# A change to a kernel

A Trainium2 kernel in raw Bass. Each change is traced through the code before it is run; then its result is given, and at the end why.

## The inputs

The reference program's inputs, by name, type and shape:

~~~text
x: float32 [3125, 160]
src: int32 [103125]
dst: int32 [103125]
edge_attr_4: float32 [103125, 4]
edge_attr_64: float32 [103125, 64]
node_vec1: float32 [3125, 1]
L0_gnn_lin1_ws: float32 [64, 64]
L0_gnn_lin1_wv: float32 [32, 32]
L0_gnn_fc_w1: float32 [64, 64]
L0_gnn_fc_w2: float32 [64, 224]
L0_gnn_sc_ws: float32 [64, 96]
L0_gnn_sc_wv: float32 [32, 32]
L0_gnn_lin2_ws: float32 [96, 96]
L0_gnn_lin2_wv: float32 [128, 32]
L1_gnn_W1: float32 [64, 64]
L1_gnn_W2: float32 [32, 64]
L1_gnn_W3: float32 [64, 32]
L1_gnn_W4: float32 [32, 32]
L1_gnn_W5: float32 [32, 32]
L1_gnn_Ws: float32 [64, 64]
L1_gnn_Wv: float32 [32, 32]
~~~

## The kernel

This version passes the check below. Parts that the changes do not touch are left out, as marked.

~~~python
import numpy as np
from contextlib import ExitStack
import concourse.bass as bass
# ... lines 4 to 9 stand in the diff
RMAX = bass.bass_isa.ReduceOp.max
P = 128
N = 3125
E = 103125
NT = -(-N // P)
NPAD = NT * P
S_CH, V_CH = 64, 32
VC = 3 * V_CH
D = S_CH + VC
W_N = 2 * S_CH + 3 * V_CH
S_OUT = 96
PRE = S_OUT + VC
TILES = 7
CHUNKS = ((0, 4), (4, 7))
GROUP = TILES * P
UNROLL = 4
GROUPS = -(-E // GROUP)
ITERS = GROUPS // UNROLL
assert GROUPS == ITERS * UNROLL
E_PAD = GROUPS * GROUP
REAL = -(-E // P) - (GROUPS - 1) * TILES
SHORT = tuple(tuple(u == UNROLL - 1 and REAL <= a for a, b in CHUNKS) for u in range(UNROLL))
TOP, LOW = (0, 1, 4, 5), (2, 3, 6)
HID = len(TOP) * P
HALVES = 2
PAIR = UNROLL // HALVES
WIN = 32
ACC_W = NPAD + WIN
EPS = 1e-5
BLOCKS = 14
MSG = BLOCKS * WIN
# ... lines 41 to 46 left out
ROWS = (S_OUT, D // 2)
PLANES_OF = (((1, 3, 4), tuple(range(PLANES[0]))), (tuple(range(PLANES[1])),) * 2)
BATCH = 5
ROOT_AT = (2, 7, 12, 17)
ROOTS = (0, 18, NT)
# ... lines 52 to 60 stand in the diff
assert LEAD == PERIOD - 1
ROW_TILES = (2, 2)
# ... lines 63 to 66 left out
RAW = TILES + CHUNKS[0][1]
RAW_SLOTS = 4
# ... lines 69 to 71 left out
def build(nc, x, node_vec, x_node, src_idx, src_rows0, src_rows1, src_by_row, node_id, dst_idx, edge_sh, edge_feat, ident, iota, lin_sc, lin_sc_scale,
          fc1, fc2, big0, big0_scale, l1_pair, l1_pair_scale, l1_out, l1_out_scale, out):
    table = [nc.dram_tensor(f"node_table_{l}", (NPAD, D), F32, kind="Internal").ap() for l in range(2)]
# ... lines 75 to 79 left out
    with ctx:
        def sb(name, shape, dt=F32):
            return ctx.enter_context(nc.sbuf_tensor(name, shape, dt))
        def ps(name, shape):
# ... lines 84 to 102 stand in the diff
        span = sb("span", [1, GROUPS])
        place = sb("place", [1, GROUPS])
        place_i = sb("place_i", [1, GROUPS], I32)
        turns_f = sb("turns_f", [1, 1])
        turns_i = sb("turns_i", [1, 3], I32)
# ... lines 108 to 110 left out
        warm = sb("warm", [P, 1])
        ident_sb = sb("ident_sb", [P, P])
# ... lines 113 to 119 stand in the diff
        raw_var = sb("raw_var", [P, RAW, 2])
        raw_k = sb("raw_k", [P, RAW])
# ... lines 122 to 132 left out
        shift = sb("shift", [P, NT])
        sig = sb("sig", [P, 4, S_OUT])
        val = sb("val", [P, 4, D])
        g = sb("g", [P, UNROLL * TILES + 2, D])
# ... lines 137 to 148 stand in the diff
        big0_k = prod[:, 0, :, :].rearrange("p t c -> p (t c)")[:, 0:PLANES[0] * PRE].rearrange("p (m c) -> p m c", c=PRE)
        w_ps = ps("w_ps", [P, 2, 4, 256])
        banks = w_ps[:].rearrange("p h t c -> p (h t c)").rearrange("p (b c) -> p b c", c=512)
        hid_ps = ps("hid_ps", [P, HID])
        sums = ps("sums", [P, 2, 512])
        mixed = ps("mixed", [P, 512])
# ... lines 155 to 160 stand in the diff
        x_in = [sem(f"x_in{b}") for b in range(len(batches))]
        dst_in = sem("dst_in")
# ... lines 163 to 225 left out
        h1_ready = sem("h1_ready")
        h1_by_dve = sem("h1_by_dve")
        scaled = sem("scaled")
        rows1_out = sem("rows1_out")
        added = sem("added")
        weights_ready = sem("weights_ready")
# ... lines 232 to 237 stand in the diff
        pieces = [range(*ends) for ends in PIECES]
        by_dve = [tiles for tiles in pieces if tiles[0] >= BY_ACT]
        thirds = [range(t, min(t + THIRD, NT)) for t in range(0, NT, THIRD)]
# ... lines 241 to 247 stand in the diff
            for t in tiles:
                last = nc.vector.bn_stats(stats[:, t, :], X[:, t, :])
            last.then_inc(stats_done, 1)
            dve.wait_ge(stats_done, n + 1)
            for t in tiles:
                last = nc.vector.bn_aggr(mean_var[:, t, :], stats[:, t, :])
            last.then_inc(var_done, 1)
# ... lines 255 to 526 left out
        def edge_layer(layer):
# ... lines 528 to 533 left out
            gathered = [[sem(L + f"gathered{u}{h}") for h in range(len(CHUNKS))] for u in range(UNROLL)]
            hid_done = sem(L + "hid_done")
            silu_done = sem(L + "silu_done")
            w_done = sem(L + "w_done")
            prod_done = sem(L + "prod_done")
            hot_done = sem(L + "hot_done")
            sel_done = sem(L + "sel_done")
            agg_done = sem(L + "agg_done")
            turn_done = sem(L + "turn_done")
            lin2_done = sem(L + "lin2_done")
            lin2_copied = sem(L + "lin2_copied")
            acc_done = sem(L + "acc_done")
            gather_begun = sem(L + "gather_begun")
# ... lines 547 to 575 stand in the diff
                total = eng.value_load(turns_i[0:1, 2:3], min_val=1, max_val=-(-N // WIN))
                return eng.Fori(0, total)
            def pass_over(eng, r):
                end = eng.snap(GROUPS * r + GROUPS)
                eng.wait_ge(acc_done, end)
                eng.sem_inc(pass_left, 1)
# ... lines 582 to 602 left out
            def slot(p, u, j):
                if u == UNROLL - 1 and j >= CHUNKS[1][0] and 0 <= p < ROW_TILES[layer]:
                    n = j - CHUNKS[1][0]
                    return (UNROLL * TILES - 3 + 2 * n) if p == 0 else (UNROLL * TILES - 2 + n)
                return u * TILES + j
            def by_row_at(p, u, j):
                return j == TILES - 1 and u == UNROLL - 1 and 0 <= p < ROW_TILES[layer]
# ... lines 610 to 619 left out
            def begin_rows(eng, i, f, e, again):
                if again:
                    eng.wait_ge(prod_done if own_weights else agg_done, eng.snap((2 if own_weights else 1) * UNROLL * f))
                eng.wait_ge(by_row_in[layer][i], eng.snap(16 * e + 16))
                eng.sem_inc(pass_left, 1)
            def sync(sp):
# ... lines 626 to 628 left out
                with passes(sp) as r:
                    q = sp.snap(ITERS * r)
                    sp.wait_ge((rows_out, rows1_out)[layer], 16 * (len(HEAD_PIECES), len(pieces))[layer])
                    sp.sem_inc(pass_left, 1)
# ... lines 633 to 635 left out
                    with sp.Fori(1, PERIODS) as k:
                        e = sp.snap(PERIODS * r + k)
                        for part in range(PERIOD):
                            it = sp.snap(PERIOD * k + part)
# ... lines 640 to 646 stand in the diff
                                sp.dma_start(g[:, 0:RAW, :].rearrange("p t c -> p (t c)"), first_rows).then_inc(first_landed, 16)
                                sp.wait_ge(first_landed, sp.snap(16 * r + 16))
                                sp.sem_inc(first_back, 1)
# ... lines 650 to 656 left out
                    sp.wait_ge(named_in[layer], end)
                    rows_end(sp, 0, r)
            def rows_end(eng, i, r):
                eng.wait_ge(by_row_in[layer][i], eng.snap(16 * PERIODS * r + 16 * (PERIODS + 1)))
                eng.sem_inc(pass_left, 1)
            def sync_turn(sp, f, it, part, e, k):
                a, b = sum(PARTS[:part]), sum(PARTS[:part + 1])
                some = a + (b - a) // 4
# ... lines 665 to 671 stand in the diff
                if part == PERIOD - 1:
                    load_by_row(sp, 0, k + 1)
            def more_feat(sp, f, it, h):
                if own_weights:
                    used = sp.snap(UNROLL * f + (h + 1) * PAIR)
                    sp.wait_ge(hid_done, used)
                    if isinstance(it, int):
# ... lines 679 to 687 stand in the diff
                brought = own_weights and u * TILES + CHUNKS[h][1] <= RAW
                if brought and isinstance(it, int) and it == 0:
                    eng.wait_ge(first_ready, u * TILES + CHUNKS[h][1])
                    eng.wait_ge(first_back, eng.snap(pass_of[eng] + 1))
                    return
                turns = eng.snap((ITERS - 1) * pass_of[eng] + it) if SHORT[u][h] or brought else f
                eng.wait_ge(gathered[u][h], ours * turns + (0 if brought else ours))
            def gpsimd(pool):
                def gather(f, it, u):
                    skip = max(0, min(RAW - u * TILES, TILES)) if own_weights and it == 0 else 0
                    if skip == TILES:
                        return
                    if own_weights and it == 1 and u == 0:
                        pool.wait_ge(first_out, 16)
                    if it:
                        used = pool.snap((2 if own_weights else 1) * (UNROLL * f + (u + 1 - UNROLL)))
# ... lines 704 to 719 stand in the diff
                    pool.sem_inc(gather_begun, 1)
                    for it in range(ITERS):
                        f = pool.snap(q + it)
                        for u in range(UNROLL):
                            gather(f, it, u)
                    if own_weights:
                        for h, (a, b) in enumerate(RAW_SETS):
                            pool.wait_ge(raw_in[h], 16 * (b - a))
                        nc.gpsimd.tensor_tensor(pool_sb[:, 1:2], pool_sb[:, 0:1], pool_sb[:, 0:1], ALU.add).then_inc(pool_set, 1)
                        pool.wait_ge(pool_set, pool.snap(r + 2))
                        pool.sem_inc(pool_seen, 1)
                    pass_over(pool, r)
            def scalar(act):
                def silu(f, o, s):
                    act.wait_ge(hid_done, UNROLL * f + (o + 1))
                    if s is None or s >= 2:
                        act.wait_ge(w_done, 2 * UNROLL * f + (2 * o - 2))
                    nc.scalar.activation(hid[:, o % 2, :], hid_ps[:], ACT.Silu,
                                         scale=float(S_CH) ** -0.5).then_inc(silu_done, 1)
# ... lines 739 to 753 stand in the diff
                    part = (p + 1) % PERIOD
                    tile = e if part else e + 1
                    n = part * UNROLL + o
                    shares = SHARES[layer]
# ... lines 758 to 763 left out
                def stage(f, it, o, s, p, e, k):
                    if own_weights:
                        if s == GROUPS - 1:
# ... lines 767 to 781 stand in the diff
                        if s is None or s + 1 < GROUPS:
                            silu(f, o + 1, None if s is None else s + 1)
                    if o % UNROLL == own_weights and (s is None or s >= UNROLL):
                        copy(f, 1 if o >= UNROLL else 0)
                    row_part(f, it, o, s, p, e, k)
                if ROW_TILES[layer] == 2:
                    load_by_row(act, 1, 0)
                with passes(act) as r:
                    stages(act, r, stage, GROUPS + 2)
                    if ROW_TILES[layer] == 2:
                        rows_end(act, 1, r)
            def vector(dve):
                def select(f, it, o, s):
                    if s is None or s >= 2:
                        dve.wait_ge(agg_done, UNROLL * f + (o - 1))
# ... lines 797 to 800 left out
                    nc.vector.tensor_tensor(hot[:, 0:n, :], steps.unsqueeze(1).to_broadcast([P, n, WIN]),
                                            rel[:, at].unsqueeze(2).to_broadcast([P, n, WIN]),
                                            ALU.is_equal).then_inc(hot_done, 1)
                    dve.wait_ge(hot_done, UNROLL * f + (o + 1))
                    nc.vector.tensor_tensor(sel[:, o % 2, 0:n, :].rearrange("p t (k n) -> p t k n", k=4),
# ... lines 806 to 831 stand in the diff
                    b = min(b, tiles_of(s))
                    n = b - a
                    w = w_ps[:, h, 0:n, :]
                    at = [slot(p, u, j) for j in range(a, b)]
# ... lines 836 to 857 left out
                def turn(f, o, s):
                    dve.wait_ge(agg_done, UNROLL * f + (o + 1))
                    if o % UNROLL == 0 and s != 0:
                        dve.wait_ge(lin2_done, f)
                    nc.vector.transpose(turned_all[:, o % UNROLL, 0:planes, :].rearrange("p c n -> p (c n)"),
                                        sums[:, o % 2, 0:width]).then_inc(turn_done, 1)
                def accumulate(f, it, some, end):
                    at = it if end else it - 1
                    bases = [dve.value_load(place_i[0:1, bass.ds(UNROLL * at + o, 1)], min_val=0, max_val=NPAD) for o in some]
                    for o, base in zip(some, bases):
# ... lines 868 to 872 left out
                        nc.vector.tensor_tensor(to, to, lin_out[:, :, o * WIN:(o + 1) * WIN], ALU.add).then_inc(acc_done, 1)
                def stage(f, it, o, s, p, e, k):
                    if s == 0:
                        dve.wait_ge(node_id_in, 16)
                        if own_weights:
                            dve.wait_ge(named_in[layer], 16 * f + 16)
# ... lines 879 to 889 stand in the diff
                            products(f, it, o, 0, s, p, e)
                            if tiles_of(s) == TILES:
                                products(f, it, o, 1, s, p, e)
                            if o == UNROLL - 1 and s != GROUPS - 1:
                                if s == GROUPS - 1 - UNROLL:
                                    dve.wait_ge(named_in[layer], 16 * f + 32)
# ... lines 896 to 904 stand in the diff
                    if o >= UNROLL:
                        if o == UNROLL + 1:
                            accumulate(f, it, range(UNROLL), 1)
                    elif o >= 2 and (s is None or UNROLL <= s < GROUPS - 2):
# ... lines 909 to 915 left out
            def tensor(pe):
# ... lines 917 to 924 left out
                def edge_weights(f, o, h, s):
                    if h == 0:
                        pe.wait_ge(silu_done, UNROLL * f + (o + 1))
                    if s is None or s >= 1:
                        pe.wait_ge(prod_done, 2 * UNROLL * f + (2 * o + h - 1))
                    a, b = CHUNKS[h]
                    for j in range(2):
                        for part, k in ((TOP, 0), (LOW, 1)):
                            if 2 * h + j < len(part) and part[2 * h + j] < tiles_of(s):
                                at = slice(k * S_CH, (k + 1) * S_CH)
                                last = nc.tensor.matmul(w_ps[:, h, part[2 * h + j] - a, 0:W_N],
                                                        hid[at, o % 2, (2 * h + j) * P:(2 * h + j + 1) * P], fc2_sb[at, :],
                                                        tile_position=(k * S_CH, 0), start=True, stop=True)
                    last.then_inc(w_done, 1 if tiles_of(s) == TILES else 2)
                def aggregate(f, it, o, s, p, e):
                    n = tiles_of(s)
# ... lines 941 to 947 stand in the diff
                    for j in range(n):
                        if not own_weights and j in (a for a, b in CHUNKS):
# ... lines 950 to 957 stand in the diff
                        if own_weights:
                            for k in range(4):
                                c, step = PLANE_AT[k]
                                at = slice(k * WIN, (k + 1) * WIN)
                                row = prod[:, o % 2, j, c * WIN:c * WIN + step * width]
                                row = row.rearrange("p (m s n) -> p m s n", s=step, n=WIN)[:, :, 0, :]
                                last = nc.tensor.matmul(sums[at, o % 2, 0:width].rearrange("p (m n) -> p m n", n=WIN),
                                                        sel[:, o % 2, j, at], row,
                                                        tile_position=(0, k * WIN), **first_last)
                        else:
# ... lines 968 to 979 stand in the diff
                    pe.wait_ge(turn_done, UNROLL * f + UNROLL * end)
                    for r in range(2):
                        of = PLANES_OF[layer][r]
                        for m in of:
                            last = nc.tensor.matmul(lin_ps[:, r, :].rearrange("p (u n) -> p u n", n=WIN),
                                                    big[:, m, r * rows_of:(r + 1) * rows_of], turned_all[:, :, m, :],
                                                    start=(m == of[0]), stop=(m == of[-1]))
                    last.then_inc(lin2_done, 1)
                def stage(f, it, o, s, p, e, k):
# ... lines 989 to 1000 stand in the diff
                        if s == 0:
                            hidden(f, 0, 0)
                        if s is None or s < GROUPS:
# ... lines 1004 to 1023 left out
        def tensor_mid(pe):
# ... lines 1025 to 1033 left out
            for m in range(PLANES[1]):
# ... lines 1035 to 1039 left out
                last.then_inc(comp_done, 1)
            pe.wait_ge(comp_copied, PLANES[1])
        def scalar_mid(act):
# ... lines 1043 to 1049 left out
            for t in range(NT):
                gate(t)
            root(act, parts[0], 0, var1_step, root1_done)
            act.wait_ge(norm1_ready, 1)
# ... lines 1054 to 1059 stand in the diff
                nc.scalar.activation(big1_sb[:, m, :], banks[:, m % BANKS, 0:D], ACT.Copy).then_inc(comp_copied, 1)
        def vector_mid(dve):
            n = 0
            for t in range(NT + 2):
# ... lines 1064 to 1078 left out
                if u >= 0:
                    dve.wait_ge(x_ready, u + 1)
                    last = nc.vector.bn_stats(stats[:, u, :], X[:, u, :])
                    if u == parts[n][-1]:
# ... lines 1083 to 1086 left out
                        last.then_inc(var1_step, 1)
                        n += 1
            n = 0
            for i, own in enumerate(by_dve):
# ... lines 1091 to 1094 left out
                for u in own:
                    last = nc.vector.tensor_scalar(H[:, u, :], X[:, u, :], rstd[:, u:u + 1], shift[:, u:u + 1], ALU.mult, ALU.add)
                last.then_inc(scaled, 1)
                dve.wait_ge(scaled, i + 1)
                at = slice(own[0], own[-1] + 1)
                nc.vector.tensor_scalar(H[:, at, :], H[:, at, :], 0.0, None, ALU.max).then_inc(h1_by_dve, 1)
            assert n == len(parts)
            dve.wait_ge(h1_by_dve, len(by_dve))
# ... lines 1103 to 1119 stand in the diff
                    sp.wait_ge(h1_ready, tiles[-1] + 1)
                else:
                    sp.wait_ge(h1_by_dve, by_dve.index(tiles) + 1)
                sp.dma_start(table_v[1][:, at, :], H[:, at, :]).then_inc(rows1_out, 16)
        def tensor_tail(pe):
            for b, tiles in enumerate(thirds):
                if b >= BANKS:
                    pe.wait_ge(y_ready, b - BANKS + 1)
                for t in tiles:
                    for r in range(2):
                        c = (t - tiles[0]) * D + r * ROWS[1]
                        last = nc.tensor.transpose(banks[:, b % BANKS, c:c + ROWS[1]], acc[1][:, r, t * P:(t + 1) * P],
                                                   ident_sb[0:ROWS[1], 0:ROWS[1]])
                last.then_inc(node1_done, 1)
# ... lines 1134 to 1192 left out
    def put(k, at, half, to, weights):
        full[k, at[half], :, to] = weights
# ... lines 1195 to 1198 left out
        a, b, own = (i + 1) % 3, (i + 2) % 3, slice(S_OUT + i, PRE, 3)
# ... lines 1200 to 1252 left out
def kernel(x, src, dst, edge_attr_4, edge_attr_64, node_vec1, L0_gnn_lin1_ws, L0_gnn_lin1_wv, L0_gnn_fc_w1,
# ... lines 1254 to 1262 left out
    e_src, e_dst, e_sh = pad(src, E_PAD), pad(dst, E_PAD, "edge"), pad(edge_attr_4, E_PAD)
    by_tile = pad(edge_attr_64, E_PAD).reshape(GROUPS, TILES, P, S_CH).transpose(0, 3, 1, 2)
    feat = np.zeros((GROUPS, 2, S_CH, len(TOP), P), np.float32)
    feat[:, 0] = by_tile[:, :, TOP]
    feat[:, 1, :, 0:len(LOW)] = by_tile[:, :, LOW]
    feat = feat.reshape(GROUPS // PAIR, PAIR, P, HID).transpose(0, 2, 1, 3).reshape(GROUPS // PAIR, P, PAIR * HID)
# ... lines 1269 to 1278 left out
    k_v = 64.0 ** -0.5 * 16.0 ** -0.5 * 128.0 ** -0.5
    ks = np.concatenate([_ones(k_s, 64, 96), _ones(k_s * 3.0 ** -0.5, 32, 96)])
# ... lines 1281 to 1288 stand in the diff
        "x": pad(x, NPAD),
# ... lines 1290 to 1297 stand in the diff
        "edge_sh": by_edge(e_sh),
        "edge_feat": np.ascontiguousarray(feat),
        "ident": np.eye(P, dtype=np.float32),
        "iota": np.tile(np.arange(WIN, dtype=np.float32), (P, 1)),
# ... lines 1302 to 1320 left out
~~~

## The check

Each version is built for the chip and then run in the instruction-level simulator with its race detector on. The run must end, and the outputs must be finite and agree with the reference within bounds. A version can fail by a data race, a semaphore race, a deadlock, NaN or inf, wrong values, a read of memory that it has not written, or a refusal by the build. The simulator fills memory that was never written with NaN and refuses most reads of bytes that still belong to an earlier tile.

## Change 1, to the kernel above

~~~diff
--- before.py
+++ after.py
@@ -4,6 +4,7 @@
 from concourse import mybir
 F32 = mybir.dt.float32
 I32 = mybir.dt.int32
+F32R = mybir.dt.float32r
 ALU = mybir.AluOpType
 ACT = mybir.ActivationFunctionType
 AXX = mybir.AxisListType.X
@@ -52,9 +53,14 @@
 BY_ACT = 12
 PIECES = ((0, 2), (BY_ACT, 15), (2, 5), (15, 18), (5, 8), (18, 22), (8, BY_ACT), (22, NT))
 THIRD = 3
-PICKED = ((2,), (0, 2))
-MORE_AT = ((), (0,1,2))
-PICK_ROWS = ((2,), (0, 1, 2))
+PICKED0 = 2
+PICKS = ((0, 6), (1, 5), (1, 6), (2, 6), (3, 5))
+MATCH_OF = (0, 1, 2, 0, 1)
+BANK_OF = (0, 1, 2, 3, 1)
+NP = len(PICKS)
+EARLY = 3
+LAST_OF = [max((k for k in range(i) if MATCH_OF[k] == MATCH_OF[i]), default=max(k for k in range(NP) if MATCH_OF[k] == MATCH_OF[i]) - NP) - i for i in range(NP)]
+PICK_ROWS = (1, NP)
 PERIOD = 3
 LEAD = ITERS % PERIOD
 PERIODS = ITERS // PERIOD
@@ -84,19 +90,29 @@
             return ctx.enter_context(nc.psum_tensor(name, shape, F32))
         def sem(name):
             return ctx.enter_context(nc.semaphore(name))
-        acc0_all = sb("acc0", [P, 2, ACC_W])
+        arena_at = -(-nc.sbuf_base // 32) * 32
+        ARENA = 2 * HID + 2 * TILES * MSG + HALVES * PAIR * HID + 2 * ACC_W
+        arena = sb("arena", [P, ARENA])
+        def arena_part(a, n):
+            assert a + n <= ARENA
+            return arena[:, a:a + n]
+        AT_FEAT = 2 * HID + 2 * TILES * MSG
+        AT_ACC0 = AT_FEAT + HALVES * PAIR * HID
+        work = arena_part(0, AT_FEAT)
+        feat = arena_part(AT_FEAT, HALVES * PAIR * HID).rearrange("p (h c) -> p h c", h=HALVES)
+        acc0_all = arena_part(AT_ACC0, 2 * ACC_W).rearrange("p (r n) -> p r n", r=2)
         acc0 = acc0_all[0:ROWS[0], :, :]
         acc1 = sb("acc1", [P, 2, ACC_W])
         acc = (acc0, acc1[0:ROWS[1], :, :])
         hT = acc1[:, :, 0:NPAD]
         X = sb("X", [P, NT, D])
+        H_at = -(-nc.sbuf_base // 32) * 32
         H = sb("H", [P, NT, D])
         a_col = sb("a_col", [P, NT])
         src = sb("src", [P, GROUPS * TILES], I32)
         dst = sb("dst", [P, GROUPS * TILES], I32)
         rel = sb("rel", [P, GROUPS * TILES])
         sh = sb("sh", [P, GROUPS * TILES, 4])
-        feat = sb("feat", [P, HALVES, PAIR * HID])
         first = sb("first", [P, GROUPS])
         least = sb("least", [P, 2, GROUPS])
         both = sb("both", [P, 2, GROUPS])
@@ -113,7 +129,7 @@
         iota_sb = sb("iota_sb", [P, WIN])
         node_id_sb = sb("node_id_sb", [P, NT])
         by_row = [sb(f"by_row{i}", [1, P], I32) for i in range(2)]
-        named = sb("named", [P, max(map(len, PICK_ROWS)), P], I32)
+        named = sb("named", [P, max(PICK_ROWS), P], I32)
         lin = sb("lin", [P, S_ALL + V_ALL])
         lin_k = sb("lin_k", [P, S_ALL + V_ALL])
         raw_stats = sb("raw_stats", [P, RAW, 6])
@@ -137,12 +153,15 @@
         sel = sb("sel", [P, 2, TILES, 4 * WIN])
         turned_all = sb("turned", [P, UNROLL, PLANES[0], WIN])
         lin_sb = sb("lin_sb", [S_OUT, 2, UNROLL * WIN])
-        work = sb("work", [P, 2 * HID + 2 * TILES * MSG])
         hid = work[:, 0:2 * HID].rearrange("p (b c) -> p b c", b=2)
         prod = work[:, 2 * HID:].rearrange("p (b t c) -> p b t c", b=2, t=TILES)
         by_tile = lambda row: row.rearrange("p (t e) -> p t e", e=P)
-        match = ((by_tile(acc1[:, 1, 0:NPAD]),),
-                 (by_tile(work[:, 0:NPAD]), by_tile(work[:, NPAD:2 * NPAD]), by_tile(acc0_all[:, 0, 0:NPAD])))
+        match0 = by_tile(acc1[:, 1, 0:NPAD])
+        SPLIT = NT * 2 * D
+        assert SPLIT + 2 * NPAD <= ARENA and NPAD <= NT * D
+        split = nc.alloc_sbuf_tensor_at("split", [P, NT, 2 * D], F32R, offset=arena_at)
+        match = [nc.alloc_sbuf_tensor_at(f"match{b}", [P, NT, P], F32R, offset=at)
+                 for b, at in enumerate((arena_at + 4 * SPLIT, arena_at + 4 * (SPLIT + NPAD), H_at))]
         raw = prod[:, 1, :, :].rearrange("p t c -> p (t c)")[:, 0:RAW * (D + 1)].rearrange("p (t c) -> p t c", c=D + 1)
         rawT = work[:, 0:2 * HID].rearrange("p (s c n) -> p s c n", c=2, n=P)
         blank = prod[:, 0, :, :].rearrange("p t c -> p (t c)")[:, 0:HID]
@@ -155,6 +174,10 @@
         hot = mixed[:, 0:TILES * WIN].rearrange("p (t n) -> p t n", n=WIN)
         steps = mixed[:, TILES * WIN:(TILES + 1) * WIN]
         wanted = mixed[:, 512 - P:512]
+        early_named = hid_ps[:, 0:EARLY * P].rearrange("p (i e) -> p i e", e=P)
+        late_named = (hid_ps[:, EARLY * P:HID], wanted)
+        wanted_of = [early_named[:, i, :] for i in range(EARLY)] + list(late_named)
+        assert len(wanted_of) == NP and (EARLY + 1) * P == HID
         BANKS = 4
         CHUNK_N = [slice(c, min(c + 512, NPAD)) for c in range(0, NPAD, 512)]
         batches = [range(b, b + BATCH) for b in range(0, NT, BATCH)]
@@ -232,6 +255,9 @@
         comp_done = sem("comp_done")
         comp_copied = sem("comp_copied")
         node1_done = sem("node1_done")
+        feat_idle = sem("feat_idle")
+        upper_ready = sem("upper_ready")
+        split_ready = sem("split_ready")
         y_ready = sem("y_ready")
         y_out = sem("y_out")
         parts = [range(a, b) for a, b in zip(ROOTS, ROOTS[1:])]
@@ -241,7 +267,7 @@
         def load_feat(sp, chunk, h):
             sp.dma_start(feat[:, h, :], edge_feat[bass.ds(chunk, 1), :, :].rearrange("a p c -> (a p) c")).then_inc(feat_in[h], 16)
         def load_named(sp, layer, it):
-            n = len(PICK_ROWS[layer])
+            n = PICK_ROWS[layer]
             sp.dma_start(named[:, 0:n, :].rearrange("p u e -> p (u e)"),
                          (src_rows0, src_rows1)[layer][bass.ds(it, 1), :].to_broadcast([P, n * P])).then_inc(named_in[layer], 16)
         def spread(dve, tiles, n, stats_done, var_done):
@@ -547,29 +573,22 @@
             pass_left = sem(L + "pass_left")
             named_read = sem(L + "named_read")
             row_landed = [sem(L + f"row_landed{i}") for i in range(2)]
+            named_cast = sem(L + "named_cast")
+            late_cast = sem(L + "late_cast")
             match_done = sem(L + "match_done")
             found = sem(L + "found")
             found_copied = sem(L + "found_copied")
             pass_of = {}
-            more_at, pick_rows = MORE_AT[layer], PICK_ROWS[layer]
-            def picks_of(p):
-                return pick_rows if p in more_at else PICKED[layer]
-            def picks_before(f, p, e):
-                n = len(more_at)
-                return len(PICKED[layer]) * f + (n * e + (n if p < 0 else sum(m < p for m in more_at)) if n else 0)
-            def pick_number(f, p, e, i, nxt=0):
-                if nxt:
-                    f, p, e = f + 1, (p + 1 if p != PERIOD - 1 else 0), (e + 1 if p in (-1, PERIOD - 1) else e)
-                return picks_before(f, p, e) + i
-            def pick_after(o, s, p, ahead):
+            def picks_at(o, s, ahead):
                 u, nxt = (o + ahead) % UNROLL, (o + ahead) // UNROLL
-                then = picks_of((p + 1) % PERIOD if nxt and p >= -1 else p)
-                if not own_weights and u in then and (s is None or s + ahead < GROUPS):
-                    return then.index(u), nxt
-                return None
-            def fetched(p, s, u):
-                return u in picks_of(p) and not (own_weights and s is not None and not UNROLL <= s < GROUPS - UNROLL)
-            found_at = sums[:, 0:1, 256:512] if own_weights else banks
+                if s is not None and s + ahead >= GROUPS:
+                    return []
+                return [(i, nxt) for i in range(NP) if PICKS[i][0] == u]
+            def exists(i, s):
+                return s is None or s < GROUPS and PICKS[i][1] < tiles_of(s)
+            def fetched(s):
+                return s is None or UNROLL <= s < GROUPS - UNROLL
+            found_at = sums[:, 0, 256:256 + D]
             def tiles_of(s):
                 return REAL if s == GROUPS - 1 else TILES
             def passes(eng):
@@ -640,7 +659,7 @@
                             sync_turn(sp, sp.snap(q + it), it, part, e, k)
                     for it in range(PERIOD * PERIODS, ITERS):
                         f = sp.snap(q + it)
-                        more_rows(sp, f, it, it - (ITERS - PERIOD), sp.snap(PERIODS * r + (PERIODS - 1)))
+                        more_rows(sp, f, it)
                         if it == ITERS - 1:
                             if own_weights:
                                 sp.wait_ge(prod_done, sp.snap(2 * UNROLL * f + 3))
@@ -665,7 +684,7 @@
                 if part == 0:
                     begin_rows(sp, 0, f, e, not isinstance(k, int))
                 fetch_rows(sp, mybir.EngineType.SP, 0, a, some)
-                more_rows(sp, f, it, part - LEAD if isinstance(k, int) else (part - LEAD) % PERIOD, e if part == PERIOD - 1 else e - 1)
+                more_rows(sp, f, it)
                 more_feat(sp, f, it, 0)
                 fetch_rows(sp, mybir.EngineType.SP, 0, some, b)
                 more_feat(sp, f, it, 1)
@@ -679,9 +698,8 @@
                         load_feat(sp, (HALVES * it + HALVES + h) % (HALVES * ITERS), h)
                     else:
                         load_feat(sp, sp.snap(HALVES * it + (HALVES + h)), h)
-            def more_rows(sp, f, it, p, e):
-                used = sp.snap(pick_number(f, p, e, 0, 1))
-                sp.wait_ge(named_read, used)
+            def more_rows(sp, f, it):
+                sp.wait_ge(named_read, sp.snap(f + 1))
                 load_named(sp, layer, (it + 1) % ITERS if isinstance(it, int) else sp.snap(it + 1))
             def wait_gathered(eng, f, it, u, h):
                 ours = 16 * (CHUNKS[h][1] - CHUNKS[h][0])
@@ -704,16 +722,21 @@
                         pool.wait_ge(prod_done if own_weights else agg_done, used)
                         pool.sem_inc(gather_begun, 1)
                     p = (it - LEAD) % PERIOD if it >= LEAD else -1
-                    tiles = min(tiles_of(UNROLL * it + u), TILES - fetched(p, UNROLL * it + u, u) - by_row_at(p, u, TILES - 1))
-                    ends = [min(b, tiles) for a, b in CHUNKS]
-                    for j in range(skip, tiles):
-                        h = 0 if j < CHUNKS[0][1] else 1
-                        missing = CHUNKS[h][1] - ends[h] if j == ends[h] - 1 else 0
-                        at = TILES * (UNROLL * it + u) + j
-                        nc.gpsimd.indirect_dma_start(
-                            out=g[:, slot(p, u, j), :], out_offset=None, in_=table[layer],
-                            in_offset=bass.IndirectOffsetOnAxis(ap=src[:, at:at + 1], axis=0),
-                        ).then_inc(gathered[u][h], 16 + 16 * missing)
+                    group = UNROLL * it + u
+                    n = tiles_of(group)
+                    others = {TILES - 1} if by_row_at(p, u, TILES - 1) else set()
+                    if own_weights:
+                        others |= {TILES - 1} if u == PICKED0 and fetched(group) else set()
+                    else:
+                        others |= {j for v, j in PICKS if v == u}
+                    for h, (a, b) in enumerate(CHUNKS):
+                        own = [j for j in range(max(a, skip), min(b, n)) if j not in others]
+                        for j in own:
+                            missing = b - max(a, skip) - len(own) if j == own[-1] else 0
+                            nc.gpsimd.indirect_dma_start(
+                                out=g[:, slot(p, u, j), :], out_offset=None, in_=table[layer],
+                                in_offset=bass.IndirectOffsetOnAxis(ap=src[:, TILES * group + j:TILES * group + j + 1], axis=0),
+                            ).then_inc(gathered[u][h], 16 + 16 * missing)
                 with passes(pool) as r:
                     q = pool.snap(ITERS * r)
                     pool.wait_ge((rows_out, rows1_out)[layer], 16 * (len(HEAD_PIECES), len(pieces))[layer])
@@ -739,15 +762,24 @@
                 def copy(f, end):
                     act.wait_ge(lin2_done, f + end)
                     nc.scalar.activation(lin_out, lin_ps, ACT.Copy).then_inc(lin2_copied, 1)
-                def put(f, p, e, u, i, nxt, first):
-                    act.wait_ge(found, pick_number(f, p, e, i, nxt) + 1)
+                def put(f, first):
+                    act.wait_ge(found, f + 1)
                     if not first:
-                        free = UNROLL * nxt + u + 1 - UNROLL
-                        if own_weights:
-                            act.wait_ge(prod_done, 2 * UNROLL * f + 2 * free)
-                        else:
-                            act.wait_ge(agg_done, UNROLL * f + free)
-                    nc.scalar.activation(g[:, slot(-1, u, TILES - 1), :], found_at[:, i, 0:D], ACT.Copy).then_inc(found_copied, 1)
+                        act.wait_ge(prod_done, 2 * UNROLL * f + 2 * (PICKED0 + 1 - UNROLL))
+                    nc.scalar.activation(g[:, slot(-1, PICKED0, TILES - 1), :], found_at, ACT.Copy).then_inc(found_copied, 1)
+                def cast_early(f, nxt):
+                    act.wait_ge(named_in[layer], 16 * f + (16 * nxt + 16))
+                    if nxt:
+                        act.wait_ge(match_done, NP * f + EARLY)
+                    nc.scalar.activation(early_named, named[:, 0:EARLY, :], ACT.Copy).then_inc(named_cast, 1)
+                def cast_late(f, nxt):
+                    if nxt:
+                        act.wait_ge(match_done, NP * f + NP)
+                    nc.scalar.activation(late_named[0], named[:, EARLY, :], ACT.Copy)
+                    nc.scalar.activation(late_named[1], named[:, EARLY + 1, :], ACT.Copy).then_inc(late_cast, 1)
+                    act.wait_ge(named_cast, f + (nxt + 1))
+                    act.wait_ge(late_cast, f + (nxt + 1))
+                    act.sem_inc(named_read, 1)
                 def row_part(f, it, o, s, p, e, k):
                     if ROW_TILES[layer] < 2 or o >= UNROLL or p < -1 or (p == PERIOD - 1 and s is not None):
                         return
@@ -767,15 +799,19 @@
                             nc.scalar.activation(acc[1][:, 1, :], zero[0:ROWS[1], :].to_broadcast([ROWS[1], ACC_W]),
                                                  ACT.Copy).then_inc(acc1_clear, 1)
                         if o == 1:
-                            if fetched(p, s, 2):
-                                put(f, p, e, 2, 0, 0, s == 1)
+                            if fetched(s):
+                                put(f, s == 1)
                             else:
                                 act.sem_inc(found_copied, 1)
                     else:
                         if s == 0:
-                            put(f, p, e, 0, 0, 0, True)
-                        if pick_after(o, s, p, 1):
-                            put(f, p, e, (o + 1) % UNROLL, *pick_after(o, s, p, 1), s is not None and s + 1 < UNROLL)
+                            cast_early(f, 0)
+                            cast_late(f, 0)
+                        if s is None or s < GROUPS - UNROLL:
+                            if o == 1:
+                                cast_early(f, 1)
+                            if o == 3:
+                                cast_late(f, 1)
                     if own_weights:
                         if s == 0:
                             silu(f, 0, 0)
@@ -806,26 +842,42 @@
                                             hot[:, 0:n, :].unsqueeze(2).to_broadcast([P, n, 4, WIN]),
                                             sh[:, at, :].unsqueeze(3).to_broadcast([P, n, 4, WIN]),
                                             ALU.mult).then_inc(sel_done, 1)
-                def compare(f, p, e, u, i, nxt, fresh):
-                    m = pick_number(f, p, e, i, nxt)
-                    if i == 0:
-                        dve.wait_ge(named_in[layer], 16 * f + (16 * nxt + 16))
-                    if i or not fresh:
-                        dve.wait_ge(match_done, m)
-                    nc.vector.tensor_copy(wanted, named[:, pick_rows.index(u), :]).then_inc(named_read, 1)
-                    dve.wait_ge(named_read, m + 1)
-                    if not fresh:
-                        dve.wait_ge(found, m if own_weights else m - 1)
+                def match_rows(f):
+                    dve.wait_ge(named_in[layer], 16 * f + 32)
+                    dve.wait_ge(match_done, f + 1)
+                    nc.vector.tensor_copy(wanted, named[:, 0, :]).then_inc(named_read, 1)
+                    dve.wait_ge(named_read, f + 2)
+                    dve.wait_ge(found, f + 1)
                     wide = [P, NT, P]
-                    nc.vector.tensor_tensor(match[layer][i], wanted.unsqueeze(1).to_broadcast(wide),
+                    nc.vector.tensor_tensor(match0, wanted.unsqueeze(1).to_broadcast(wide),
                                             node_id_sb[:].unsqueeze(2).to_broadcast(wide),
                                             ALU.is_equal).then_inc(match_done, 1)
+                def compare(f, i, nxt, s):
+                    if not exists(i, s):
+                        dve.sem_inc(match_done, 1)
+                        return
+                    dve.wait_ge(named_cast if i < EARLY else late_cast, f + (nxt + 1))
+                    n = NP * nxt + i + LAST_OF[i] + 1
+                    if not (s is not None and s < UNROLL and n <= 0):
+                        dve.wait_ge(found, NP * f + n)
+                    wide = [P, NT, P]
+                    nc.vector.tensor_tensor(match[MATCH_OF[i]][:], wanted_of[i].unsqueeze(1).to_broadcast(wide),
+                                            node_id_sb[:].unsqueeze(2).to_broadcast(wide),
+                                            ALU.is_equal).then_inc(match_done, 1)
+                def join(f, p, i, nxt, s):
+                    if not exists(i, s):
+                        dve.sem_inc(found_copied, 1)
+                        return
+                    u, j = PICKS[i]
+                    dve.wait_ge(found, NP * f + (NP * nxt + i + 1))
+                    nc.vector.tensor_reduce(g[:, slot(p, u, j), :], banks[:, BANK_OF[i], 0:2 * D].rearrange("p (h c) -> p c h", h=2),
+                                            AXX, ALU.add).then_inc(found_copied, 1)
                 def products(f, it, o, h, s, p, e):
                     u = o % UNROLL
                     dve.wait_ge(w_done, 2 * UNROLL * f + (2 * o + h + 1))
                     wait_gathered(dve, f, it, u, h)
-                    if h and fetched(p, s, u):
-                        dve.wait_ge(found_copied, pick_number(f, p, e, picks_of(p).index(u)) + 1)
+                    if h and u == PICKED0 and fetched(s):
+                        dve.wait_ge(found_copied, f + 1)
                     elif h and by_row_at(p, u, TILES - 1):
                         dve.wait_ge(row_landed[p], 16 * P * e + 16 * P)
                     a, b = CHUNKS[h]
@@ -879,11 +931,24 @@
                             dve.sem_inc(named_read, 1)
                             dve.sem_inc(match_done, 1)
                         else:
-                            compare(f, p, e, PICKED[layer][0], 0, 0, True)
-                    if s is None or s < GROUPS:
+                            for u in range(2):
+                                for i, nxt in picks_at(0, s, u):
+                                    compare(f, i, nxt, s + u)
+                    live = s is None or s < GROUPS
+                    before = None if s is None else s - 1
+                    if live:
                         select(f, it, o, s)
-                        if pick_after(o, s, p, 2):
-                            compare(f, p, e, (o + 2) % UNROLL, *pick_after(o, s, p, 2), s is not None and s + 2 < UNROLL)
+                    if not own_weights:
+                        if s is None or 1 <= s <= GROUPS:
+                            turn(f, o - 1, before)
+                        if s == 0:
+                            for i, nxt in picks_at(o, s, 0):
+                                join(f, p, i, nxt, s)
+                        for i, nxt in picks_at(o, s, 2) if live else []:
+                            compare(f, i, nxt, None if s is None else s + 2)
+                        for i, nxt in picks_at(o, s, 1) if live else []:
+                            join(f, p, i, nxt, None if s is None else s + 1)
+                    if live:
                         if s == GROUPS - 2:
                             accumulate(f, it, range(UNROLL), 0)
                         if own_weights:
@@ -896,9 +961,9 @@
                                     dve.sem_inc(named_read, 1)
                                     dve.sem_inc(match_done, 1)
                                 else:
-                                    compare(f, p, e, 2, 0, 1, False)
-                    if s is None or 1 <= s <= GROUPS:
-                        turn(f, o - 1, None if s is None else s - 1)
+                                    match_rows(f)
+                    if own_weights and (s is None or 1 <= s <= GROUPS):
+                        turn(f, o - 1, before)
                     if s == GROUPS:
                         nc.vector.tensor_scalar(rel[:], rel[:], float(WIN), None, ALU.subtract)
                         nc.vector.tensor_scalar(place[:], place[:], float(WIN), float(NPAD), ALU.add, ALU.min)
@@ -941,7 +1006,7 @@
                     pe.wait_ge(sel_done, UNROLL * f + (o + 1))
                     if s is None or s >= 2:
                         pe.wait_ge(turn_done, UNROLL * f + (o - 1))
-                    if own_weights and o == 0 and fetched(p, s, 2):
+                    if own_weights and o == 0 and fetched(s):
                         pe.wait_ge(found_copied, f + 1)
                     if o % UNROLL == 1 and (s is None or s >= UNROLL):
                         pe.wait_ge(lin2_copied, f)
@@ -950,8 +1015,8 @@
                             wait_gathered(pe, f, it, o, 1 if j else 0)
                         if not own_weights and by_row_at(p, o % UNROLL, j):
                             pe.wait_ge(row_landed[p], 16 * P * e + 16 * P)
-                        if not own_weights and j == TILES - 1 and fetched(p, s, o % UNROLL):
-                            pe.wait_ge(found_copied, pick_number(f, p, e, picks_of(p).index(o % UNROLL)) + 1)
+                        if not own_weights and (o % UNROLL, j) in PICKS:
+                            pe.wait_ge(found_copied, NP * f + (PICKS.index((o % UNROLL, j)) + 1))
                         if own_weights and j in (a for a, b in CHUNKS):
                             pe.wait_ge(prod_done, 2 * UNROLL * f + (2 * o + (1 if j else 0) + 1))
                         first_last = dict(start=(j == 0), stop=(j == n - 1))
@@ -968,12 +1033,20 @@
                             last = nc.tensor.matmul(sums[:, o % 2, 0:D], sel[:, o % 2, j, :],
                                                     g[:, slot(p, o % UNROLL, j), :], **first_last)
                     last.then_inc(agg_done, 1)
-                def find(f, p, e, i, nxt, first=False):
-                    if own_weights and not first:
+                def find0(f, first):
+                    if not first:
                         pe.wait_ge(turn_done, UNROLL * f - 1)
-                    pe.wait_ge(match_done, pick_number(f, p, e, i, nxt) + 1)
+                    pe.wait_ge(match_done, f + 1)
                     for t in range(NT):
-                        last = nc.tensor.matmul(found_at[:, i, 0:D], match[layer][i][:, t, :], H[:, t, :],
+                        last = nc.tensor.matmul(found_at, match0[:, t, :], H[:, t, :], start=(t == 0), stop=(t == NT - 1))
+                    last.then_inc(found, 1)
+                def find(f, i, nxt, s):
+                    if not exists(i, s):
+                        pe.sem_inc(found, 1)
+                        return
+                    pe.wait_ge(match_done, NP * f + (NP * nxt + i + 1))
+                    for t in range(NT):
+                        last = nc.tensor.matmul(banks[:, BANK_OF[i], 0:2 * D], match[MATCH_OF[i]][:, t, :], split[:, t, :],
                                                 start=(t == 0), stop=(t == NT - 1))
                     last.then_inc(found, 1)
                 def lin2(f, end):
@@ -989,12 +1062,14 @@
                     before = None if s is None else s - 1
                     if not own_weights:
                         if s == 0:
-                            find(f, p, e, 0, 0)
-                        if pick_after(o, s, p, 1):
-                            find(f, p, e, *pick_after(o, s, p, 1))
+                            pe.wait_ge(split_ready, 1)
+                            for i, nxt in picks_at(o, s, 0):
+                                find(f, i, nxt, s)
+                        for i, nxt in picks_at(o, s, 1) if s is None or s < GROUPS else []:
+                            find(f, i, nxt, None if s is None else s + 1)
                     elif o == 1:
-                        if fetched(p, s, 2):
-                            find(f, p, e, 0, 0, s == 1)
+                        if fetched(s):
+                            find0(f, s == 1)
                         else:
                             pe.sem_inc(found, 1)
                     if own_weights:
@@ -1054,6 +1129,11 @@
             root(act, parts[1], 1, var1_step, root1_done)
             for u in range(BY_ACT):
                 normalise(u, h1_ready)
+            act.wait_ge(feat_idle, 1)
+            act.wait_ge(h1_ready, BY_ACT)
+            nc.scalar.activation(split[:, 0:BY_ACT, 0:D], H[:, 0:BY_ACT, :], ACT.Copy).then_inc(upper_ready, 1)
+            act.wait_ge(h1_by_dve, len(by_dve))
+            nc.scalar.activation(split[:, BY_ACT:, 0:D], H[:, BY_ACT:, :], ACT.Copy).then_inc(upper_ready, 1)
             nc.scalar.activation(acc[1][:, 0, :], zero[0:ROWS[1], :].to_broadcast([ROWS[1], ACC_W]), ACT.Copy).then_inc(acc1_clear, 1)
             for m in range(PLANES[1]):
                 act.wait_ge(comp_done, m + 1)
@@ -1103,17 +1183,24 @@
             nc.vector.tensor_tensor(X[:, BY_ACT:, :], X[:, BY_ACT:, :], H[:, BY_ACT:, :], ALU.add).then_inc(added, 1)
             dve.wait_ge(h1_ready, BY_ACT)
             nc.vector.tensor_tensor(X[:, 0:BY_ACT, :], X[:, 0:BY_ACT, :], H[:, 0:BY_ACT, :], ALU.add).then_inc(added, 1)
+            for h, at in enumerate((slice(0, BY_ACT), slice(BY_ACT, NT))):
+                dve.wait_ge(upper_ready, h + 1)
+                last = nc.vector.tensor_tensor(split[:, at, D:2 * D], H[:, at, :], split[:, at, 0:D].bitcast(F32), ALU.subtract)
+            last.then_inc(split_ready, 1)
             then = Steps(dve, edge_set)
             windows(then)
             dve.wait_ge(pair_in, 64)
             nc.vector.tensor_tensor(pair[:], pair[:], pair_k[:], ALU.mult)
             nc.vector.tensor_tensor(wout[:], wout[:], wout_k[:], ALU.mult).then_inc(weights_ready, 1)
             dve.wait_ge(acc1_clear, 2)
+            dve.wait_ge(split_ready, 1)
+            dve.wait_ge(rows1_out, 16 * len(pieces))
         def gpsimd_mid(pool):
             for t in range(NT):
                 pool.wait_ge(val_ready, t + 1)
                 nc.gpsimd.tensor_tensor(X[:, t, :], X[:, t, :], val[:, t % BANKS, :], ALU.add).then_inc(x_ready, 1)
         def sync_mid(sp):
+            sp.sem_inc(feat_idle, 1)
             for tiles in pieces:
                 at = slice(tiles[0], tiles[-1] + 1)
                 if tiles[0] < BY_ACT:
@@ -1281,8 +1368,8 @@
     kv = np.concatenate([_ones(k_v, 96, 32), _ones(k_v * 2.0 ** -0.5, 32, 32)])
     c0, c1 = (S_CH + V_CH) ** -0.5, (3.0 / (S_CH + 2 * V_CH)) ** 0.5
     inv3, inv6 = 3.0 ** -0.5, 6.0 ** -0.5
-    by_turn = e_src.reshape(ITERS, UNROLL, TILES, P)[:, :, TILES - 1, :]
-    picked_rows = lambda layer: np.ascontiguousarray(by_turn[:, PICK_ROWS[layer], :].reshape(ITERS, -1))
+    by_turn = e_src.reshape(ITERS, UNROLL, TILES, P)
+    picked_rows = lambda picks: np.ascontiguousarray(np.concatenate([by_turn[:, u, j] for u, j in picks], 1))
     by_turn_last = e_src.reshape(ITERS, UNROLL, TILES, P)[:, UNROLL - 1, TILES - 1, :]
     by_row = np.concatenate([by_turn_last[[LEAD + i + PERIOD * (k % PERIODS) for k in range(PERIODS + 1)]] for i in range(2)])
     arrays = {
@@ -1290,8 +1377,8 @@
         "node_vec": np.ascontiguousarray(pad(node_vec1, NPAD).reshape(NT, P).T),
         "x_node": np.concatenate([pad(x, NPAD), pad(node_vec1, NPAD)], 1),
         "src_idx": by_edge(e_src),
-        "src_rows0": picked_rows(0),
-        "src_rows1": picked_rows(1),
+        "src_rows0": picked_rows([(PICKED0, TILES - 1)]),
+        "src_rows1": picked_rows(PICKS),
         "src_by_row": np.ascontiguousarray(by_row),
         "node_id": np.arange(NPAD, dtype=np.float32).reshape(NT, P).T.copy(),
         "dst_idx": by_edge(e_dst),
~~~

### Trace

1. The diff in order.
- It adds the F32R dtype and new constants (PICKS, MATCH_OF, BANK_OF, NP=5, EARLY=3, LAST_OF).
- It adds an arena holding work, feat and acc0, and records H_at.
- `named` grows to 5 rows.
- `split` and three F32R `match` tensors are laid over the arena and H.
- `wanted_of` now lies in hid_ps and mixed.
- New semaphores are feat_idle, upper_ready, split_ready, named_cast and late_cast.
- Pick helpers, more_rows and the gather counts are rewritten.
- ACT gets cast_early and cast_late. DVE gets match_rows, compare and join. PE gets find0 and find.
- The mid phase builds split. The host arrays are rewritten.

2. Constants. NT=25, NPAD=3200, D=160, GROUPS=116, ITERS=29, REAL=806-805=1, HID=512, MSG=448. ARENA = 1024+6272+2048+6464 = 15808 floats. Feat starts at 7296 and acc0 at 9344. Split covers 0..8000, match0 8000..11200, match1 11200..14400. Both asserts hold (14400 <= 15808, 3200 <= 4000). The space adds only alignment and three more `named` rows.

3. Does split overwrite live feat? Columns 7296..8000 are feat. ACT waits for `feat_idle`, which SP increments at the start of sync_mid. The waits on the last feat loads would be in omitted lines 650-656, so no fault is printed. Acc0 starts above 8000, so split does not touch it.

4. Is match2 over H safe? Readers of the mid phase's H are the rows1 DMAs, the ACT copies into split, and DVE. `dve.wait_ge(rows1_out, 16 * len(pieces))` and the `upper_ready` waits precede layer 1's compares. This closes. Split's writers are ACT (upper half) and DVE (`H - hi`), and PE waits on split_ready. Each find output is 320 fp32 columns, inside one bank.

5. Do the gather counts still reach 48 on chunk 1? Layer 1, u=1: others={5,6}, own=[4], missing=2, so 16+32=48. For u=3 with a row tile, own=[4], again 48. Layer 0, it=0, u=1: skip=4, so chunk 0 is empty and chunk 1 gives 3*16. The last group has n=1, own=[0], missing=3, giving 64, and SHORT covers chunk 1. The counts are right.

6. Match buffer reuse. LAST_OF = (-2,-2,-5,-3,-3). Compare 0 of the next turn waits found >= 5f+4, which is find 3, the last reader of match0. Compare 3 waits 5f+1 and compare 4 waits 5f+2. These are correct. At s<4 the waits with n<=0 are skipped for i=0,1,2.

7. Bank reuse between PE and DVE. Find 4 and find 1 share bank 1. Compare 4 runs in DVE stage 1, after join 1 in stage 0, and compare 1 of the next turn runs in stage 3, after join 4 in stage 2. Each find waits for its compare, so the reads have ended. Bank 1 closes.

8. Are joins into g free of old readers? Join 4 at o=2 follows select's wait agg_done >= 4f+1, beyond the 4f needed. Join 0 at o=3 has agg_done >= 4f+2, beyond the 4f+1 needed. Joins 1 and 2 at o=0 have 4f-1 against a need of 4f-2. All hold.

9. Is hid_ps shared safely between ACT and DVE in layer 1? It is one 2 KiB bank: early_named takes columns 0..384 and late_named[0] takes 384..512. At s=0, ACT runs `cast_early(f, 0)`, whose last instruction increments named_cast to 1. Then `cast_late(f, 0)` follows with nxt=0, so it has no match_done wait, and writes `late_named[0]`. On DVE, compare 0 waits only `named_cast` >= 1 and then reads hid_ps columns 0..128, broadcast over 3200 elements, for several microseconds. Both are released by the same cast, and nothing orders ACT's write to hid_ps against DVE's read of hid_ps. The columns differ but the bank and all four quadrants are the same. The Trainium skill's PSUM page says that ScalarE and VectorE on one bank and quadrant collide even at disjoint columns, and that the guard must be by bank.

10. Does it recur in steady state? `cast_early(f, 1)` at o=1 waits match_done >= 5f+3. Compare 3, numbered 5f+4, runs in DVE stage 0 and reads hid_ps columns 384..512. The lin2_done >= f that ACT waited for in its copy needs turn 4f, which DVE issues before compare 3. Compare 3 therefore remains unordered with the cast.

11. The mixed bank. ACT now writes `wanted` (columns 384..512) in cast_late after match_done >= 5f+5. DVE's select at o=2 writes `hot` in the same bank, waiting on agg_done. Before the change DVE wrote wanted itself. Now no semaphore separates them.

12. Increments without work. In the last turn `find(f,4,...)` has exists false, since 5 < 1 fails, so `pe.sem_inc(found, 1)` runs at o=2. Find 3 was issued at o=1. No printed wait between them requires find 3 to complete, and a sequencer increment does not wait for a matmul in flight. Join 3's wait for 5f+4 might then be met by the wrong increment. This comes only in the last turn, and lines 1004-1023 are left out. On DVE the matching increment in stage 1 follows select's hot_done wait, issued after compare 3, so that side is better covered.

13. Weighing. Steps 9 to 11 give ACT and DVE accesses to one PSUM bank without order, first at the first stage of layer 1, where the two are released together. Step 12 is later and depends partly on omitted lines. Layout, counts and buffer reuse hold. The forecast is a PSUM bank conflict in hid_ps, with the semaphore overlap on `found` second.

Verdict before the run: it fails with a data race (chance of passing: 30 in 100).

### Result

The version failed with a data race.

~~~text
PsumBankConflict: PSUM bank conflict (core 0): DVE READ(hid_ps) and the earlier Activation WRITE(hid_ps) both use PSUM bank 4, partitions 0-31, and nothing orders them: the earlier instruction is Activation instruction #1470 and engine DVE is only synchronized with Activation instructions through #1469.
Prior Instruction I-12188 : ACT Activation out=[dt.float32@hid_ps_set+384:[[512, 128], [1, 128]]] in=[dt.int32@named_set+384:[[640, 128], [1, 128]], 0, 1, 0] func=ActivationFunctionType.Copy 
Current Instruction I-16809 : DVE TensorTensor wait:S[l1_named_cast]>=R[DVE_tmp_16806] out=[dt.float32r@match0_50_set:[[3200, 128], [1, 3200]]] in=[dt.float32@hid_ps_set:[[512, 128], [0, 25], [1, 128]], dt.float32@node_id_sb_set:[[25, 128], [1, 25], [0, 128]]] op=AluOpType.is_equal  update:S[l1_match_done]++1
~~~

## Trying a fix

Steps 9, 10 and 11 found this. ACT #1470 is `cast_late` writing `hid_ps` column 384; DVE waited only on `l1_named_cast`, covering #1469. The repair needs each bank quiet while ACT writes: one cast fills `hid_ps`, DVE writes `wanted` in `mixed`. Step 12's unordered `found` increment needs a wait.

~~~diff
--- before.py
+++ after.py
@@ -59,5 +59,5 @@
 BANK_OF = (0, 1, 2, 3, 1)
 NP = len(PICKS)
-EARLY = 3
+EARLY = 4
 LAST_OF = [max((k for k in range(i) if MATCH_OF[k] == MATCH_OF[i]), default=max(k for k in range(NP) if MATCH_OF[k] == MATCH_OF[i]) - NP) - i for i in range(NP)]
 PICK_ROWS = (1, NP)
@@ -176,7 +176,6 @@
         wanted = mixed[:, 512 - P:512]
         early_named = hid_ps[:, 0:EARLY * P].rearrange("p (i e) -> p i e", e=P)
-        late_named = (hid_ps[:, EARLY * P:HID], wanted)
-        wanted_of = [early_named[:, i, :] for i in range(EARLY)] + list(late_named)
-        assert len(wanted_of) == NP and (EARLY + 1) * P == HID
+        wanted_of = [early_named[:, i, :] for i in range(EARLY)] + [wanted]
+        assert len(wanted_of) == NP and EARLY * P == HID
         BANKS = 4
         CHUNK_N = [slice(c, min(c + 512, NPAD)) for c in range(0, NPAD, 512)]
@@ -575,5 +574,4 @@
             row_landed = [sem(L + f"row_landed{i}") for i in range(2)]
             named_cast = sem(L + "named_cast")
-            late_cast = sem(L + "late_cast")
             match_done = sem(L + "match_done")
             found = sem(L + "found")
@@ -773,12 +771,4 @@
                         act.wait_ge(match_done, NP * f + EARLY)
                     nc.scalar.activation(early_named, named[:, 0:EARLY, :], ACT.Copy).then_inc(named_cast, 1)
-                def cast_late(f, nxt):
-                    if nxt:
-                        act.wait_ge(match_done, NP * f + NP)
-                    nc.scalar.activation(late_named[0], named[:, EARLY, :], ACT.Copy)
-                    nc.scalar.activation(late_named[1], named[:, EARLY + 1, :], ACT.Copy).then_inc(late_cast, 1)
-                    act.wait_ge(named_cast, f + (nxt + 1))
-                    act.wait_ge(late_cast, f + (nxt + 1))
-                    act.sem_inc(named_read, 1)
                 def row_part(f, it, o, s, p, e, k):
                     if ROW_TILES[layer] < 2 or o >= UNROLL or p < -1 or (p == PERIOD - 1 and s is not None):
@@ -807,10 +797,7 @@
                         if s == 0:
                             cast_early(f, 0)
-                            cast_late(f, 0)
                         if s is None or s < GROUPS - UNROLL:
                             if o == 1:
                                 cast_early(f, 1)
-                            if o == 3:
-                                cast_late(f, 1)
                     if own_weights:
                         if s == 0:
@@ -857,5 +844,11 @@
                         dve.sem_inc(match_done, 1)
                         return
-                    dve.wait_ge(named_cast if i < EARLY else late_cast, f + (nxt + 1))
+                    if i == 0:
+                        dve.wait_ge(named_in[layer], 16 * f + (16 * nxt + 16))
+                        dve.wait_ge(named_cast, f + (nxt + 1))
+                        if nxt:
+                            dve.wait_ge(match_done, NP * f + NP)
+                        nc.vector.tensor_copy(wanted, named[:, EARLY, :]).then_inc(named_read, 1)
+                    dve.wait_ge(named_cast if i < EARLY else named_read, f + (nxt + 1))
                     n = NP * nxt + i + LAST_OF[i] + 1
                     if not (s is not None and s < UNROLL and n <= 0):
@@ -1043,4 +1036,5 @@
                 def find(f, i, nxt, s):
                     if not exists(i, s):
+                        pe.wait_ge(found, NP * f + (NP * nxt + i))
                         pe.sem_inc(found, 1)
                         return
~~~

Compares 0 to 3 now end before ACT's next cast, and compare 0 of the next turn waits for it; `mixed` is left to DVE. `named_read` still rises once a turn, after both readers. DVE's stage 2 waits for ACT's stage 1, which needs nothing of DVE later than compare 3 in stage 0, so no cycle appears. The main risk is a later fault in layer 1, in the overlays or in omitted lines, that the first fault hid. Chance of passing: 66 in 100.

The patched version passed the check.

The pass confirms that the bank overlap in `hid_ps` is gone; the patched version was not run on a chip. The patch cures it. It gives up part of the change: DVE, not ACT, casts the fifth row, and ACT's cast for the next turn waits for compare 3, where `cast_early` had waited for compare 2. The added `found` wait closes step 12's gap by reading; no run tested that hunk alone.

## Why change 1 failed

The deciding rule is that ScalarE and VectorE need an order per PSUM bank and quadrant, even at disjoint columns. The Trainium skill's PSUM page states it. Before the change DVE both wrote and read `wanted`, so no second engine touched those rows.

A chip would be harmed if the two accesses overlap in time: that page reports the collision error for this pair, with wrong data read.

The trace in hindsight. Step 9 decided it: it names the pair, the columns and the missing order. The try credits steps 9, 10 and 11 with the reported pair, but only step 9 names it; steps 10 and 11 name other pairs.

Step 2 is false in "three more `named` rows". The old `PICK_ROWS` had at most 3 entries and the new `NP` is 5, so two rows are added.

Step 10 names the same bank fault in later turns (not run). In the patched version `EARLY` is 4, so the next cast waits for `5f+4`, which covers compare 3. Step 11 rests partly on left-out lines 797 to 800 of `select`. Its overlap in `mixed` is gone in the patched version, since DVE writes `wanted` again.

Step 12 also leans on left-out lines. The patched version adds `pe.wait_ge(found, NP * f + (NP * nxt + i))` before that increment, which orders it after the finds already issued. The results settle neither step 11 nor step 12.

To carry over. When a change moves a staging row into PSUM or hands its write to another engine, list every access to that whole bank and check that each pair on different engines that shares a quadrant is ordered, even at disjoint columns. A semaphore raised by the first of two writes to the bank does not cover the second.
